# A change to a kernel

A Trainium2 kernel in raw Bass. Each change is traced through the code before it is run; then its result is given, and at the end why.

## The inputs

From the reference program:

~~~python
kernel_name = 'mk_flamingo_gated_d1_seqx_r8_1a7bbb'
~~~

The reference program's inputs, by name, type and shape:

~~~text
x: float32 [16, 64, 512]
ctx_4096: float32 [16, 64, 512]
g_xattn: float32 [1]
g_ffn: float32 [1]
L0_ffn_W_gate: float16 [1792, 512]
L0_ffn_W_up: float16 [1792, 512]
L0_ffn_W_down: float16 [512, 1792]
~~~

## The kernel

This version passes the check below. Parts that the changes do not touch are left out, as marked.

~~~python
import numpy as np
import concourse.bass as bass
import concourse.mybir as mybir
B, L, D = 16, 64, 512
M = 1792
TOP = 8
P = 128
PAIRS = B // 2
KT = D // P
MT = M // P
CH = D // P
EPS = 1e-5
GONE = -3.0e38
SPEC = 1.0 / 64
# ... lines 15 to 28 left out
    last = np.zeros((L, 2))
# ... lines 30 to 32 left out
    even = np.hstack([plain, plain])
# ... lines 34 to 39 left out
    lags = np.vstack([ends.T, 2 * cos(f).T, 2 * cos(f).T, none, 2 * sin(f).T, -2 * sin(f).T])
# ... lines 41 to 48 left out
WHOLE_SPECTRA = (0, 1, 2)
# ... lines 50 to 64 left out
WHOLE_CONSTS = PACKED_MIX0 + 2 * L
# ... lines 66 to 74 left out
    even = np.hstack([cos(f), nyquist, -sin(f[1:])])
# ... lines 76 to 82 left out
    twice = 2 * np.ones((half, 1))
    twice[0] = 1
    plain = np.vstack([twice * cos(f).T, nyquist.T, 2 * cos(f[1:]).T])
    turned = np.vstack([none, -2 * sin(f[1:]).T, none, 2 * sin(f[1:]).T])
    lags = np.vstack([plain, turned]) / (L * SPEC)
# ... lines 88 to 93 left out
    even, even_kv, odd, odd_v, lags, mix_even, mix_odd = spectral_matrices()
# ... lines 95 to 98 left out
def constant_table():
    forward, lags, mix_plain, mix_turned = packed_matrices()
# ... lines 101 to 110 left out
    for n, m in enumerate((mix_plain, mix_turned)):
        for part, v in enumerate(parts(m)):
            col = MIX0 + (2 * n + part) * L
# ... lines 114 to 170 stand in the diff
    for word in ORDER:
# ... lines 172 to 179 stand in the diff
    return next(g for g in GROUPS if p in g)
def ffn_steps(p):
# ... lines 182 to 193 left out
def build(nc, x, ctx, g_xattn, g_ffn, w_gate, w_up, w_down, table, table32, eye, out):
# ... lines 195 to 198 left out
    def sb(name, shape, dt=f32):
        return nc.alloc_sbuf_tensor(name, shape, dt)
    x_sb = sb("x_sb", [P, PAIRS, D])
# ... lines 202 to 206 left out
    consts32 = sb("consts32", [P, WHOLE_CONSTS])
    ident = sb("ident", [P, P])
    minus_half = sb("minus_half", [P, 1])
    warm = sb("warm", [P, 1])
    gates = sb("gates", [P, 2])
    gates_tanh = sb("gates_tanh", [P, 2])
    scales = sb("scales", [P, 2])
    raw_stats = sb("raw_stats", [P, 4, 6])
    mean_var = sb("mean_var", [P, 4, 2])
    var_eps = sb("var_eps", [P, 5])
    rstd = sb("rstd", [P, 5])
    shift = sb("shift", [P, 5])
    normed = sb("normed", [P, 2, D])
    q_hi = sb("q_hi", [P, 2, D], f16)
    q_lo = sb("q_lo", [P, 2, D], f16)
    k_hi = sb("k_hi", [P, 2, D], f16)
    k_lo = sb("k_lo", [P, 2, D], f16)
    v_spec = sb("v_spec", [P, 2, 2, D])
    v_turned = sb("v_turned", [P, 2, 2, D])
    k_spec = sb("k_spec", [P, 2, 2, D])
    prod = sb("prod", [P, 2, D])
    prod_hi = sb("prod_hi", [P, 2, 2, D], f16)
    prod_lo = sb("prod_lo", [P, 2, 2, D], f16)
    top8 = sb("top8", [P, 2, CH, 2, TOP])
    probs = sb("probs", [P, 2, CH, 2, L])
    expo = sb("expo", [P, 2, CH, 2, L])
    expo8 = sb("expo8", [P, 2, CH, 2, TOP])
# ... lines 234 to 239 stand in the diff
    w_lo = sb("w_lo", [P, 2, D], f16)
    mixed = sb("mixed", [P, 4, D])
    mixed_hi = sb("mixed_hi", [P, 2, 4, D], f16)
    mixed_lo = sb("mixed_lo", [P, 2, 4, D], f16)
    xn = sb("xn", [P, D])
# ... lines 245 to 248 left out
    act32 = sb("act32", [P, 2, 4 * P])
    hid32 = sb("hid32", [P, 2, 4 * P])
    hid_hi = sb("hid_hi", [P, 2, MT, P], f16)
    hid_lo = sb("hid_lo", [P, 2, MT, P], f16)
# ... lines 253 to 263 stand in the diff
        return (2 if p == 0 and m == 0 else 6) + b
    def mix_bank(p, b):
        return b if p == 0 else 6
    def gate_bank(p, s):
        return (0, 6, 0, 2)[s] if p == 0 else 2 * ((first_slot(p) + s) % 2)
    def up_bank(p, s):
# ... lines 270 to 272 left out
    sem = nc.alloc_semaphore
    x_loaded = [sem(f"x_loaded{p}") for p in range(PAIRS)]
    ctx_loaded = [sem(f"ctx_loaded{p}") for p in range(PAIRS)]
    whole_first, whole_loaded, packed_loaded = sem("whole_first"), sem("whole_loaded"), sem("packed_loaded")
    packed_mix_loaded = sem("packed_mix_loaded")
# ... lines 278 to 283 stand in the diff
    rstd1, shift1, normed1 = sem("rstd1"), sem("shift1"), sem("normed1")
    raw2, stats2, eps2 = sem("raw2"), sem("stats2"), sem("eps2")
    rstd2, shift2, normed2 = sem("rstd2"), sem("shift2"), sem("normed2")
    k_high, k_low, q_high = sem("k_high"), sem("k_low"), sem("q_high")
    k_spectra, v_spectra, q_spectra = sem("k_spectra"), sem("v_spectra"), sem("q_spectra")
    k_copied, v_copied = sem("k_copied"), sem("v_copied")
    v_turns = sem("v_turns")
    v_moved = {p: sem(f"v_moved{p}") for p in MOVED}
    prod_done, prod_high = sem("prod_done"), sem("prod_high")
    lags_done, top8_done, logits_ready = sem("lags_done"), sem("top8_done"), sem("logits_ready")
    best_ready, exp_done, exp8_done = sem("best_ready"), sem("exp_done"), sem("exp8_done")
    matched, sum_done, inv_ready, masked = sem("matched"), sem("sum_done"), sem("inv_ready"), sem("masked")
    wt_done, w_high, w_spectra = sem("wt_done"), sem("w_high"), sem("w_spectra")
    mixed_done, mixed_high = sem("mixed_done"), sem("mixed_high")
    mix_done, x1_ready = sem("mix_done"), sem("x1_ready")
# ... lines 299 to 306 left out
    split_sems = {(step, v): sem(f"{step}_{'vector' if v else 'pool'}")
                  for step in ("q_lo", "p_lo", "scale", "m_lo", "w_rows_lo", "x_rows_lo") for v in (False, True)}
    order = list(steps_in_order())
    def nth(step, p, n=0):
        return [o for o in order if o[0] == step].index((step, p, n)) + 1
    def last_of(step, p):
        return max(i for i, o in enumerate([o for o in order if o[0] == step]) if o[1] == p) + 1
    def copies(p):
        return p + 2
# ... lines 316 to 319 left out
    def split_count(step, p, n):
        v = on_vector(step, p, n)
        before = [o for o in order if o[0] == step and on_vector(*o) == v]
        return split_sems[step, v], before.index((step, p, n)) + 1
    def rows(b):
        return slice(b * L, (b + 1) * L)
# ... lines 326 to 341 left out
        (first, end), tok = ffn_step(p, s)
# ... lines 343 to 346 left out
        (first, end), _ = ffn_step(p, s)
# ... lines 348 to 367 left out
    def forward32(name):
        col = PACKED0 + PACKED32.index(name) * P if name in PACKED32 else FORWARD32.index(name) * P
        return slice(col, col + P)
# ... lines 371 to 379 left out
    def lag_cols(tile, p, part):
        return tile[:, p % 2, :, part, :] if parts_of(p) == 2 else \
            tile[:, p % 2, :, :, :].rearrange("p c b l -> p (c b) l")
    def lag_sums(tile, p, part):
        return tile[:, p % 2, :, part] if parts_of(p) == 2 else \
            tile[:, p % 2, :, :].rearrange("p c b -> p (c b)")
    def lag_psum(p, part):
        if parts_of(p) == 2:
            return psum[:, lag_bank(p, part), :].rearrange("p (c b l) -> p c b l", c=CH, b=2)[:, :, part, :]
        return psum[:, lag_bank(p, 0), :].rearrange("p (c l) -> p c l", l=L)
    def twice(part):
        return probs[:, :, :, :, :].rearrange("p e c b l -> p (e c b l)")\
# ... lines 392 to 397 stand in the diff
        def _(sp):
            xv = x.rearrange("(n p) d -> p n d", p=P)
            cv = ctx.rearrange("(n p) d -> p n d", p=P)
            def load(tile, view, first, end, loaded):
# ... lines 402 to 464 left out
        def _(pool):
            nc.gpsimd.memset(minus_half[:, :], -0.5).then_inc(const_set, 1)
            def normalisers(source, n, tok, stats_done, eps_done, rstd_done, shift_done, count):
                mean, var = mean_var[tok, source, 0:1], mean_var[tok, source, 1:2]
                pool.wait_ge(stats_done, count)
                nc.gpsimd.tensor_scalar_add(var_eps[tok, n:n + 1], var, EPS).then_inc(eps_done, 1)
# ... lines 471 to 476 stand in the diff
            pool.wait_ge(const_set, 1)
            for step, p, n in order:
# ... lines 479 to 485 stand in the diff
                                            ALU.subtract).then_inc(k_low, 1)
                if step == "q_lo" and mine:
                    pool.wait_ge(q_high, nth("q_hi", p))
                    nc.gpsimd.tensor_tensor(q_lo[:, e, :], normed[:, e, :], q_hi[:, e, :],
                                            ALU.subtract).then_inc(split_sems["q_lo", False], 1)
                if step == "p_lo" and mine:
# ... lines 492 to 497 stand in the diff
                    pool.wait_ge(masked, nth("mask", p, n))
                    nc.gpsimd.tensor_tensor(w, w, lag_sums(inv_total, p, n).unsqueeze(2).broadcast_to(w.shape),
                                            ALU.mult).then_inc(split_sems["scale", False], 1)
                if step == "w_rows_lo" and mine:
# ... lines 502 to 505 left out
                                            ALU.subtract).then_inc(split_sems["w_rows_lo", False], 1)
# ... lines 507 to 509 left out
                                            ALU.subtract).then_inc(split_sems["m_lo", False], 1)
# ... lines 511 to 518 left out
                                            ALU.subtract).then_inc(split_sems["x_rows_lo", False], 1)
# ... lines 520 to 524 left out
        def _(act):
            act.wait_ge(const_set, 1)
            nc.scalar.activation(warm[:, :], minus_half[:, :], ACT.Tanh)
            def normalise(to, p, tok, n, normed_done):
                nc.scalar.activation(to, x_sb[tok, p, :], ACT.Identity, bias=shift[tok, n:n + 1],
                                     scale=rstd[tok, n:n + 1]).then_inc(normed_done, 1)
            for step, p, n in order:
                e = p % 2
                if step == "k_hi":
                    act.wait_ge(ctx_loaded[p], 16)
                    if p - 2 not in WHOLE_SPECTRA:
# ... lines 536 to 575 stand in the diff
                    act.wait_ge(v_copied, copies(p))
                    if p > 2:
                        act.wait_ge(mixed_done, 4 * p - 4)
                    nc.scalar.activation(v_turned[to:to + 32, e, :, :], v_spec[first:first + 32, e, :, :],
# ... lines 580 to 615 left out
                if step == "x_rows_hi":
                    act.wait_ge(normed2, nth("xn", p))
                    if p > 1:
                        act.wait_ge(x_moved[0][1 - e], nth_moved(p - 1))
                    nc.scalar.activation(xn_hi[:, :], xn[:, :], ACT.Copy).then_inc(x_rows_high, 1)
                if step == "x_hi":
                    act.wait_ge(xt_done, nth("xt", p, n))
                    nc.scalar.activation(xt_hi[:, e, :, tokens(p, n)],
                                         psum[:, w_bank(0, 1, n), 0:KT * L].rearrange("p (k t) -> p k t", k=KT),
# ... lines 625 to 630 stand in the diff
                    act.wait_ge(hid_done, ffn_count(p, n))
                    if p >= 2:
                        act.wait_ge(down_step, hidden_free(p, n))
                    nc.scalar.activation(hidden(hid_hi, p, n), hidden32(p, n), ACT.Copy).then_inc(hid_high, 1)
# ... lines 635 to 639 left out
        def _(dve):
            nc.vector.memset(nothing, 0.0).then_inc(nothing_set, 1)
            def layer_stats(n, p, tok, raw_done, stats_done, count):
                nc.vector.bn_stats(raw_stats[tok, n, :], x_sb[tok, p, :]).then_inc(raw_done, 1)
                dve.wait_ge(raw_done, count)
                nc.vector.bn_aggr(mean_var[tok, n, :], raw_stats[tok, n, :]).then_inc(stats_done, 1)
            for step, p, n in order:
                e = p % 2
# ... lines 648 to 656 stand in the diff
                                            ALU.subtract).then_inc(split_sems["q_lo", True], 1)
                if step == "prod":
                    dve.wait_ge(q_spectra, p + 1)
                    dve.wait_ge(k_copied, 2 * p + (n + 1 if p == 0 else 2))
                    if p - 1 in WHOLE_LAGS:
# ... lines 662 to 669 stand in the diff
                                            ALU.subtract).then_inc(split_sems["p_lo", True], 1)
                if step == "max":
                    dve.wait_ge(lags_done, nth("lags", p, n))
                    corr, top = lag_psum(p, n), lag_cols(top8, p, n)
# ... lines 674 to 681 left out
                if step == "sub8":
                    top = lag_cols(top8, p, n)
                    dve.wait_ge(top8_done, nth("max", p, n))
                    nc.vector.tensor_tensor(lag_cols(expo8, p, n), top, top[:, :, 0:1].broadcast_to(top.shape),
# ... lines 686 to 692 stand in the diff
                    if p > 2:
                        dve.wait_ge(w_rows_high, nth("w_rows_hi", p - 2))
                        dve.wait_ge(*split_count("w_rows_lo", p - 2, 0))
                    for c in range(corr.shape[1]):
                        last = nc.vector.match_replace(w[:, c, :], top[:, c, :], corr[:, c, :], GONE)
                    last.then_inc(matched, 1)
                if step == "total":
                    dve.wait_ge(exp8_done, nth("exp8", p, n))
                    nc.vector.tensor_reduce(lag_sums(total, p, n), lag_cols(expo8, p, n), AX.X,
                                            ALU.add).then_inc(sum_done, 1)
# ... lines 703 to 720 stand in the diff
                        dve.wait_ge(w_moved[1][e], nth_moved(p - 2))
                    nc.vector.tensor_tensor(w_lo_rows[:, e, :], weights(p), w_hi_rows[:, e, :],
                                            ALU.subtract).then_inc(split_sems["w_rows_lo", True], 1)
                if step == "mix_prod" and p == 0:
                    m, b = n // 2, n % 2
                    dve.wait_ge(w_spectra, nth("wspec", p, b))
# ... lines 727 to 733 stand in the diff
                    dve.wait_ge(w_spectra, nth("wspec", p))
                    if m == 0:
                        dve.wait_ge(v_copied, copies(p))
# ... lines 737 to 748 left out
                                            ALU.subtract).then_inc(split_sems["m_lo", True], 1)
# ... lines 750 to 765 left out
                if step == "x_rows_lo" and mine:
# ... lines 767 to 769 left out
                    nc.vector.tensor_tensor(xn_lo[:, :], xn[:, :], xn_hi[:, :],
                                            ALU.subtract).then_inc(split_sems["x_rows_lo", True], 1)
                if step == "x_lo":
                    dve.wait_ge(xt_high, nth("x_hi", p, n))
                    nc.vector.tensor_tensor(xt_lo[:, e, :, tokens(p, n)],
                                            psum[:, w_bank(0, 1, n), 0:KT * L].rearrange("p (k t) -> p k t", k=KT),
                                            xt_hi[:, e, :, tokens(p, n)], ALU.subtract).then_inc(xt_low, 1)
                if step == "silu":
                    a = ffn_buffer(act32, p, n)
                    dve.wait_ge(tanh_done, ffn_count(p, n))
                    nc.vector.scalar_tensor_tensor(a, a, 1.0, psum[:, gate_bank(p, n), 0:ffn_cols(p, n)], ALU.add,
                                                   ALU.mult).then_inc(silu_done, 1)
# ... lines 782 to 797 left out
        def _(pe):
# ... lines 799 to 805 left out
            def transform32(banks, name, data):
                for b in range(2):
                    last = nc.tensor.matmul(psum[:, banks[b], :], consts32[rows(b), forward32(name)], data[rows(b), :],
                                            start=True, stop=True)
                return last
# ... lines 811 to 824 left out
            for step, p, n in order:
# ... lines 826 to 833 left out
                if step == "kspec":
                    banks = [k_bank(p, b) for b in range(2)]
                    if p == 0:
# ... lines 837 to 843 stand in the diff
                        pe.wait_ge(packed_loaded, 16)
                        pe.wait_ge(ctx_loaded[p], 16)
                        last = transform32(banks, "values", ctx_sb[:, p, :])
# ... lines 847 to 851 left out
                if step == "vspec":
                    pe.wait_ge(whole_loaded, 16)
                    transform32([v_bank(p, b) for b in range(2)], "odd_v", ctx_sb[:, p, :]).then_inc(v_spectra, 1)
# ... lines 855 to 868 stand in the diff
                        pe.wait_ge(*split_count("q_lo", p, 0))
                        last = transform(banks, "query", q_hi[:, e, :], q_lo[:, e, :])
# ... lines 871 to 879 left out
                if step == "lags" and p > 0 and p in WHOLE_LAGS:
                    pe.wait_ge(prod_done, 2 * p + 2)
                    for c in range(CH):
                        for b in range(2):
                            last = nc.tensor.matmul(psum[:, lag_bank(p, b), (2 * c + b) * L:(2 * c + b + 1) * L],
                                                    prod[:, b, c * P:(c + 1) * P],
                                                    consts32[:, PACKED_LAG0:PACKED_LAG0 + L], start=True, stop=True)
# ... lines 887 to 892 stand in the diff
                        for b in range(2):
                            o = psum[:, lag_bank(p, b), (2 * c + b) * L:(2 * c + b + 1) * L]
# ... lines 895 to 897 left out
                            nc.tensor.matmul(o, high, consts[:, LAG0 + L:LAG0 + 2 * L], start=False, stop=False)
# ... lines 899 to 905 stand in the diff
                        last = nc.tensor.transpose(psum[:, lag_bank(p, n), c * P:(c + 1) * P],
                                                   twice(n)[:, c, :, :].rearrange("p u l -> p (u l)"), ident[:, :])
                    last.then_inc(wt_done, 1)
                if step == "wspec" and p == 0:
# ... lines 910 to 915 stand in the diff
                    last.then_inc(w_spectra, 1)
                if step == "wspec" and p > 0:
# ... lines 918 to 957 left out
                        last.then_inc(mix_done, 1)
                if step == "xt":
                    pe.wait_ge(normed2, nth("xn", p, n))
                    for k in range(KT):
                        last = nc.tensor.transpose(psum[:, w_bank(0, 1, n), k * L:(k + 1) * L],
                                                   xn[rows(n), k * P:(k + 1) * P], ident[rows(n), rows(n)])
                    last.then_inc(xt_done, 1)
                if step == "gate":
                    span, tok = ffn_step(p, n)
                    if p == 0:
                        if n % 2 == 0:
# ... lines 969 to 974 stand in the diff
                        if n == 0:
# ... lines 976 to 984 left out
                if step == "up":
                    span, tok = ffn_step(p, n)
                    if p == 0:
                        if n == 0:
                            pe.wait_ge(up_loaded, 16)
                        if n == 1:
                            pe.wait_ge(mixed_done, nth("mix_prod", 0, 1))
                        if n == 3:
                            pe.wait_ge(hid_done, 2)
                    widen(wu, up_bank(p, n), p, span, tok).then_inc(up_done, 1)
                if step == "down":
# ... lines 996 to 1037 left out
~~~

## The check

Each version is built for the chip and then run in the instruction-level simulator with its race detector on. The run must end, and the outputs must be finite and agree with the reference within bounds. A version can fail by a data race, a semaphore race, a deadlock, NaN or inf, wrong values, a read of memory that it has not written, or a refusal by the build. The simulator fills memory that was never written with NaN and refuses most reads of bytes that still belong to an earlier tile.

## Change 1, to the kernel above

~~~diff
--- before.py
+++ after.py
@@ -114,57 +114,57 @@
             table[:, col:col + L] = v
     return table
 ORDER = """
-warm:0 stats1:0 rstd1:0 kspec:0 q_norm:0 kcopy:0 qspec:0 kcopy:0.1 vspec:0 prod:0 stats1:1 lags:0 vcopy:0 vcopy:0.1
-prod:0.1 rstd1:1 kspec:1 max:0 lags:0.1 warm:0.1 sub:0 kcopy:1 sub8:0 match:0 exp8:0 exp:0 total:0 vcopy:1
-mask:0 max:0.1 kcopy:1.1 scale:0 sub8:0.1 wt:0 stats1:2 exp8:0.1 w_hi:0 match:0.1 gates:0 wspec:0 q_norm:1 total:0.1
-scales:0 sub:0.1 qspec:1 mix_prod:0 exp:0.1 mix_prod:0.2 mix:0 prod:1 mix:0.1 mask:0.1 prod:1.1 residual:0 lags:1 k_hi:3
-scale:0.1 rstd2:0 max:1 wt:0.1 rstd1:2 w_hi:0.1 sub:1 xn:0 wspec:0.1 match:1 k_lo:3 q_norm:2 xt:0 exp:1
-mix_prod:0.1 kspec:2 sub8:1 mix_prod:0.3 exp8:1 mix:0.2 x_hi:0 total:1 kcopy:2 x_lo:0 mix:0.3 mask:1 vcopy:2 gate:0
-scale:1 residual:0.1 kcopy:2.1 w_rows_hi:1 stats1:3 qspec:2 rstd2:0.1 tanh:0 w_t:1 up:0 prod:2 w_rows_lo:1 prod:2.1 turn:1.3
-p_hi:2 silu:0 p_hi:2.1 p_lo:2 gate:0.1 hid:0 xn:0.1 p_lo:2.1 stats1:4 xt:0.1 tanh:0.1 w_t:1.1 x_hi:0.1 silu:0.1
-rstd1:3 lags:2 x_lo:0.1 up:0.1 max:2 rstd1:4 q_norm:3 q_hi:3 gate:0.2 sub:2 q_lo:3 match:2 exp:2 h_hi:0
-wspec:1 sub8:2 kspec:3 mask:2 exp8:2 turn:2.3 tanh:0.2 mix_prod:1 up:0.2 kcopy:3 total:2 mix_prod:1.1 scale:2 kcopy:3.1
-mix_prod:1.2 gate:0.3 h_lo:0 hid:0.1 w_rows_hi:2 mix_prod:1.3 h_hi:0.1 w_t:2 mix:1 silu:0.2 vcopy:3 h_lo:0.1 hid:0.2 w_rows_lo:2
-qspec:3 h_hi:0.2 mix:1.1 tanh:0.3 prod:3 h_lo:0.2 w_t:2.1 load:5 prod:3.1 p_hi:3 up:0.3 residual:1 p_hi:3.1 p_lo:3
-k_hi:4 down:0 turn:3 p_lo:3.1 silu:0.3 hid:0.3 q_norm:4 rstd2:1 wspec:2 h_hi:0.3 lags:3 mix_prod:2 h_lo:0.3 xn:1
-down:0.1 mix_prod:2.1 x_rows_hi:1 max:3 q_hi:4 x_t:1 x_rows_lo:1 down:0.2 turn:3.1 match:3 k_lo:4 k_hi:5 down:0.3 q_lo:4
-sub:3 x_t:1.1 load:6 mix_prod:2.2 exp:3 kspec:4 turn:3.2 mix_prod:2.3 mix:2 sub8:3 mask:3 exp8:3 mix:2.1 kcopy:4
-total:3 stats1:5 scale:3 gate:1 kcopy:4.1 residual:2 rstd1:5 w_rows_hi:3 up:1 vcopy:4 w_t:3 w_rows_lo:3 out:0 tanh:1
-stats1:6 q_norm:5 k_lo:5 gate:1.1 silu:1 turn:3.3 hid:1 rstd2:2 w_t:3.1 load:7 up:1.1 tanh:1.1 rstd1:6 h_hi:1
-silu:1.1 xn:2 stats1:7 h_lo:1 qspec:4 x_rows_hi:2 wspec:3 prod:4 x_t:2 x_rows_lo:2 gate:1.2 hid:1.1 p_hi:4 prod:4.1
-h_hi:1.1 p_lo:4 mix_prod:3 p_hi:4.1 up:1.2 mix_prod:3.1 tanh:1.2 p_lo:4.1 x_t:2.1 m_hi:3 silu:1.2 turn:4 h_lo:1.1 gate:1.3
-hid:1.2 lags:4 mix_prod:3.2 h_hi:1.2 m_lo:3 down:1 m_hi:3.1 max:4 m_hi:3.2 m_lo:3.1 q_norm:6 sub:4 up:1.3 h_lo:1.2
-tanh:1.3 match:4 turn:4.1 down:1.1 m_lo:3.2 q_hi:5 silu:1.3 hid:1.3 kspec:5 mix_prod:3.3 h_hi:1.3 exp:4 h_lo:1.3 gate:2
-m_hi:3.3 sub8:4 mask:4 kcopy:5 m_lo:3.3 down:1.2 exp8:4 vcopy:5 total:4 scale:4 kcopy:5.1 down:1.3 q_lo:5 up:2
-w_rows_hi:4 out:1 tanh:2 w_t:4 w_rows_lo:4 turn:4.2 silu:2 mix:3 hid:2 k_hi:6 mix:3.1 mix:3.2 q_hi:6 k_lo:6
-qspec:5 h_hi:2 w_t:4.1 gate:2.1 prod:5 residual:3 p_hi:5 p_lo:5 up:2.1 tanh:2.1 prod:5.1 turn:4.3 rstd2:3 silu:2.1
-wspec:4 p_hi:5.1 turn:5 gate:2.2 p_lo:5.1 mix_prod:4 hid:2.1 turn:5.1 rstd1:7 mix_prod:4.1 lags:5 m_hi:4 mix_prod:4.2 h_lo:2
-up:2.2 h_hi:2.1 max:5 tanh:2.2 h_lo:2.1 xn:3 silu:2.2 gate:2.3 x_rows_hi:3 hid:2.2 up:2.3 x_t:3 x_rows_lo:3 sub:5
-tanh:2.3 h_hi:2.2 silu:2.3 down:2 k_hi:7 mix_prod:4.3 h_lo:2.2 m_hi:4.1 match:5 q_norm:7 m_lo:4 down:2.1 x_t:3.1 exp:5
-hid:2.3 m_lo:4.1 m_hi:4.2 kspec:6 sub8:5 m_lo:4.2 down:2.2 kcopy:6 mask:5 h_hi:2.3 exp8:5 gate:3 h_lo:2.3 m_hi:4.3
-total:5 vcopy:6 m_lo:4.3 kcopy:6.1 down:2.3 q_lo:6 mix:4 tanh:3 out:2 mix:4.1 scale:5 turn:5.2 mix:4.2 silu:3
-qspec:6 up:3 prod:6 prod:6.1 p_hi:6 w_rows_hi:5 p_lo:6 gate:3.1 hid:3 p_hi:6.1 w_t:5 residual:4 p_lo:6.1 up:3.1
-tanh:3.1 w_rows_lo:5 turn:5.3 silu:3.1 rstd2:4 w_t:5.1 lags:6 hid:3.1 gate:3.2 max:6 k_lo:7 xn:4 h_hi:3 match:6
-up:3.2 x_rows_hi:4 h_lo:3 tanh:3.2 x_t:4 sub:6 x_rows_lo:4 gate:3.3 silu:3.2 exp:6 q_hi:7 hid:3.2 wspec:5 tanh:3.3
-sub8:6 kspec:7 h_hi:3.1 x_t:4.1 mix_prod:5 down:3 h_hi:3.2 h_lo:3.1 silu:3.3 mix_prod:5.1 exp8:6 m_hi:5 total:6 kcopy:7
-mask:6 m_lo:5 up:3.3 kcopy:7.1 down:3.1 scale:6 hid:3.3 mix_prod:5.2 m_hi:5.1 mix_prod:5.3 h_lo:3.2 w_rows_hi:6 gate:4 m_hi:5.2
-w_t:6 q_lo:7 h_hi:3.3 turn:6 down:3.2 m_lo:5.1 tanh:4 h_lo:3.3 vcopy:7 up:4 m_lo:5.2 m_hi:5.3 turn:6.1 m_lo:5.3
-down:3.3 w_rows_lo:6 qspec:7 out:3 mix:5 prod:7 mix:5.1 w_t:6.1 mix:5.2 p_hi:7 gate:4.1 residual:5 turn:6.2 p_lo:7
-store:0 turn:6.3 up:4.1 prod:7.1 rstd2:5 tanh:4.1 silu:4 p_hi:7.1 hid:4 xn:5 wspec:6 p_lo:7.1 x_rows_hi:5 gate:4.2
-mix_prod:6 x_t:5 x_rows_lo:5 silu:4.1 m_hi:6 hid:4.1 h_hi:4 up:4.2 tanh:4.2 mix_prod:6.1 h_lo:4 mix_prod:6.2 m_hi:6.1 m_lo:6
-x_t:5.1 silu:4.2 h_hi:4.1 gate:4.3 hid:4.2 up:4.3 h_lo:4.1 tanh:4.3 mix_prod:6.3 m_hi:6.2 lags:7 silu:4.3 turn:7 m_lo:6.1
-hid:4.3 down:4 max:7 turn:7.1 m_lo:6.2 gate:5 h_hi:4.2 sub8:7 m_hi:6.3 sub:7 match:7 m_lo:6.3 exp:7 down:4.1
-h_hi:4.3 exp8:7 h_lo:4.2 mix:6 mask:7 h_lo:4.3 mix:6.1 total:7 mix:6.2 scale:7 down:4.2 residual:6 w_rows_hi:7 down:4.3
-w_t:7 rstd2:6 up:5 out:4 store:1 w_rows_lo:7 xn:6 tanh:5 gate:5.1 w_t:7.1 silu:5 hid:5 up:5.1 tanh:5.1
-h_hi:5 silu:5.1 h_lo:5 gate:5.2 hid:5.1 h_hi:5.1 x_rows_hi:6 h_lo:5.1 up:5.2 tanh:5.2 x_t:6 turn:7.2 silu:5.2 x_rows_lo:6
-wspec:7 hid:5.2 gate:5.3 x_t:6.1 up:5.3 tanh:5.3 h_hi:5.2 silu:5.3 down:5 mix_prod:7 store:2 h_lo:5.2 mix_prod:7.1 m_hi:7
-hid:5.3 m_lo:7 down:5.1 h_hi:5.3 store:3 turn:7.3 m_hi:7.1 gate:6 mix_prod:7.2 m_lo:7.1 mix_prod:7.3 m_hi:7.2 store:4 down:5.2
-m_lo:7.2 tanh:6 m_hi:7.3 h_lo:5.3 up:6 m_lo:7.3 down:5.3 mix:7 out:5 mix:7.1 mix:7.2 silu:6 gate:6.1 hid:6
-residual:7 up:6.1 tanh:6.1 h_hi:6 silu:6.1 rstd2:7 gate:6.2 hid:6.1 h_lo:6 xn:7 up:6.2 tanh:6.2 x_rows_hi:7 silu:6.2
-h_hi:6.1 x_t:7 gate:6.3 hid:6.2 h_lo:6.1 up:6.3 store:5 tanh:6.3 h_hi:6.2 x_rows_lo:7 silu:6.3 down:6 hid:6.3 h_hi:6.3
-h_lo:6.2 x_t:7.1 down:6.1 h_lo:6.3 down:6.2 down:6.3 gate:7 out:6 store:6 up:7 tanh:7 silu:7 gate:7.1 hid:7
-up:7.1 tanh:7.1 h_hi:7 silu:7.1 h_lo:7 gate:7.2 hid:7.1 h_hi:7.1 h_lo:7.1 up:7.2 tanh:7.2 silu:7.2 gate:7.3 hid:7.2
-up:7.3 h_hi:7.2 tanh:7.3 h_lo:7.2 down:7 silu:7.3 hid:7.3 h_hi:7.3 h_lo:7.3 down:7.1 down:7.2 down:7.3 out:7 store:7
+warm:0 stats1:0 rstd1:0 kspec:0 fold:0 kcopy:0 qspec:0 mean:0 kcopy:0.1 vspec:0 prod:0 prod:0.1 lags:0 vcopy:0
+stats1:1 vcopy:0.1 lags:0.1 max:0 rstd1:1 gates:0 sub:0 kspec:1 kspec:2 sub8:0 match:0 exp:0 exp8:0 q_norm:1
+total:0 scale:0 mask:0 wt:0 w_hi:0 wspec:0 vcopy:1 max:0.1 kcopy:1 sub8:0.1 sub:0.1 stats1:2 exp8:0.1 exp:0.1
+match:0.1 rstd1:2 q_norm:2 kcopy:1.1 vcopy:2 kcopy:2 kcopy:2.1 total:0.1 scale:0.1 mask:0.1 wt:0.1 w_hi:0.1 wspec:0.1 qspec:1
+mix_prod:0 mix_prod:0.2 mix:0 prod:1 prod:1.1 mix:0.1 scales:0 lags:1 residual:0 rstd2:0 qspec:2 prod:2 prod:2.1 max:1
+sub:1 xn:0 match:1 xt:0 exp:1 x_hi:0 k_hi:3 mix_prod:0.1 sub8:1 k_lo:3 mix_prod:0.3 exp8:1 mix:0.2 x_lo:0
+mask:1 mix:0.3 total:1 turn:2.3 stats1:3 scale:1 gate:0 residual:0.1 tanh:0 turn:1.3 rstd2:0.1 w_rows_hi:1 silu:0 up:0
+w_rows_lo:1 xn:0.1 p_hi:2 xt:0.1 w_t:1.1 hid:0 gate:0.1 p_hi:2.1 p_lo:2 k_hi:4 x_hi:0.1 w_t:1 p_lo:2.1 up:0.1
+h_hi:0 x_lo:0.1 tanh:0.1 silu:0.1 h_lo:0 lags:2 hid:0.1 gate:0.2 rstd1:3 max:2 sub8:2 sub:2 exp8:2 h_hi:0.1
+gate:0.3 match:2 exp:2 tanh:0.2 q_norm:3 wspec:1 total:2 tanh:0.3 kspec:3 mask:2 q_hi:3 mix_prod:1 up:0.2 scale:2
+kcopy:3 mix_prod:1.1 mix_prod:1.2 h_lo:0.1 w_rows_hi:2 mix_prod:1.3 kcopy:3.1 mix:1 w_t:2 w_rows_lo:2 silu:0.2 mix:1.1 vcopy:3 hid:0.2
+q_lo:3 w_t:2.1 load:5 stats1:4 up:0.3 h_hi:0.2 residual:1 h_lo:0.2 qspec:3 down:0 rstd2:1 prod:3 prod:3.1 p_hi:3
+silu:0.3 p_hi:3.1 p_lo:3 wspec:2 hid:0.3 xn:1 down:0.1 h_hi:0.3 p_lo:3.1 mix_prod:2 x_rows_hi:1 mix_prod:2.1 turn:3 h_lo:0.3
+x_t:1 mix_prod:2.2 lags:3 mix_prod:2.3 x_rows_lo:1 down:0.2 max:3 rstd1:4 x_t:1.1 load:6 down:0.3 sub:3 sub8:3 exp:3
+match:3 k_lo:4 mix:2 k_hi:5 q_norm:4 mix:2.1 out:0 exp8:3 turn:3.1 stats1:5 kspec:4 total:3 turn:3.2 gate:1
+mask:3 residual:2 scale:3 vcopy:4 up:1 tanh:1 rstd1:5 stats1:6 w_rows_hi:3 silu:1 turn:3.3 rstd2:2 w_t:3 gate:1.1
+hid:1 q_hi:4 w_rows_lo:3 xn:2 gate:1.2 h_hi:1 w_t:3.1 load:7 kcopy:4 h_lo:1 up:1.1 kcopy:4.1 q_lo:4 tanh:1.1
+x_rows_hi:2 silu:1.1 qspec:4 tanh:1.2 x_t:2 x_rows_lo:2 wspec:3 prod:4 up:1.2 k_lo:5 prod:4.1 x_t:2.1 p_hi:4 hid:1.1
+q_norm:5 p_lo:4 silu:1.2 p_hi:4.1 gate:1.3 h_hi:1.1 hid:1.2 p_lo:4.1 mix_prod:3 up:1.3 tanh:1.3 k_hi:6 silu:1.3 h_lo:1.1
+down:1 stats1:7 m_hi:3 h_hi:1.2 rstd1:6 hid:1.3 turn:4 lags:4 h_lo:1.2 h_hi:1.3 down:1.1 max:4 q_hi:5 q_norm:6
+q_lo:5 sub:4 turn:4.1 down:1.2 sub8:4 m_lo:3 mix_prod:3.1 exp8:4 mix_prod:3.2 m_hi:3.1 mix_prod:3.3 exp:4 gate:2 m_lo:3.1
+m_hi:3.2 match:4 turn:4.2 m_lo:3.2 up:2 m_hi:3.3 mask:4 tanh:2 h_lo:1.3 silu:2 m_lo:3.3 down:1.3 total:4 hid:2
+kspec:5 scale:4 out:1 mix:3 kcopy:5 mix:3.1 mix:3.2 h_hi:2 gate:2.1 residual:3 w_rows_hi:4 vcopy:5 w_t:4 w_rows_lo:4
+up:2.1 turn:4.3 rstd2:3 w_t:4.1 tanh:2.1 h_lo:2 kcopy:5.1 silu:2.1 gate:2.2 hid:2.1 xn:3 x_rows_hi:3 qspec:5 wspec:4
+x_t:3 x_rows_lo:3 prod:5 gate:2.3 prod:5.1 p_hi:5 x_t:3.1 tanh:2.2 up:2.2 p_lo:5 p_hi:5.1 silu:2.2 tanh:2.3 h_hi:2.1
+p_lo:5.1 up:2.3 hid:2.2 h_lo:2.1 mix_prod:4 lags:5 h_hi:2.2 silu:2.3 down:2 h_lo:2.2 max:5 rstd1:7 hid:2.3 sub:5
+h_hi:2.3 down:2.1 m_hi:4 sub8:5 mix_prod:4.1 k_lo:6 turn:5 mix_prod:4.2 down:2.2 match:5 h_lo:2.3 exp8:5 exp:5 m_lo:4
+m_hi:4.1 m_hi:4.2 total:5 down:2.3 m_lo:4.1 turn:5.1 gate:3 mask:5 k_hi:7 m_lo:4.2 out:2 q_norm:7 mix_prod:4.3 up:3
+m_hi:4.3 tanh:3 m_lo:4.3 silu:3 kspec:6 scale:5 mix:4 mix:4.1 w_rows_hi:5 mix:4.2 turn:5.2 gate:3.1 w_t:5 w_rows_lo:5
+residual:4 q_hi:6 w_t:5.1 vcopy:6 hid:3 q_lo:6 up:3.1 kcopy:6 rstd2:4 tanh:3.1 gate:3.2 kcopy:6.1 silu:3.1 xn:4
+qspec:6 tanh:3.2 wspec:5 h_hi:3 prod:6 up:3.2 h_lo:3 mix_prod:5 p_hi:6 x_rows_hi:4 hid:3.1 p_lo:6 mix_prod:5.1 x_t:4
+h_hi:3.1 gate:3.3 silu:3.2 turn:5.3 x_rows_lo:4 up:3.3 hid:3.2 prod:6.1 h_hi:3.2 h_lo:3.1 down:3 x_t:4.1 mix_prod:5.2 p_hi:6.1
+m_hi:5 h_lo:3.2 store:0 tanh:3.3 down:3.1 m_hi:5.1 silu:3.3 p_lo:6.1 hid:3.3 h_hi:3.3 m_lo:5 turn:6 lags:6 down:3.2
+max:6 h_lo:3.3 m_lo:5.1 down:3.3 sub8:6 gate:4 out:3 sub:6 mix_prod:5.3 exp:6 gate:4.1 match:6 q_hi:7 m_hi:5.2
+exp8:6 tanh:4 m_lo:5.2 up:4 turn:6.1 silu:4 k_lo:7 m_hi:5.3 up:4.1 mask:6 tanh:4.1 total:6 turn:6.2 hid:4
+scale:6 silu:4.1 turn:6.3 kspec:7 m_lo:5.3 hid:4.1 mix:5 h_hi:4 mix:5.1 q_lo:7 w_rows_hi:6 mix:5.2 h_hi:4.1 gate:4.2
+w_t:6 residual:5 w_rows_lo:6 vcopy:7 w_t:6.1 up:4.2 rstd2:5 tanh:4.2 kcopy:7 silu:4.2 store:1 h_lo:4 kcopy:7.1 gate:4.3
+h_lo:4.1 hid:4.2 up:4.3 xn:5 x_rows_hi:5 qspec:7 h_hi:4.2 wspec:6 x_t:5 x_rows_lo:5 prod:7 down:4 p_hi:7 x_t:5.1
+tanh:4.3 p_lo:7 silu:4.3 mix_prod:6 down:4.1 h_lo:4.2 hid:4.3 m_hi:6 mix_prod:6.1 mix_prod:6.2 m_lo:6 down:4.2 prod:7.1 mix_prod:6.3
+p_hi:7.1 h_hi:4.3 p_lo:7.1 gate:5 m_hi:6.1 m_hi:6.2 m_lo:6.1 m_hi:6.3 turn:7 lags:7 h_lo:4.3 up:5 max:7 tanh:5
+m_lo:6.2 silu:5 m_lo:6.3 down:4.3 hid:5 mix:6 out:4 mix:6.1 sub8:7 mix:6.2 exp8:7 h_hi:5 gate:5.1 residual:6
+turn:7.1 h_lo:5 sub:7 gate:5.2 rstd2:6 match:7 exp:7 tanh:5.1 up:5.1 tanh:5.2 mask:7 silu:5.1 total:7 up:5.2
+hid:5.1 scale:7 silu:5.2 w_rows_hi:7 gate:5.3 hid:5.2 h_hi:5.1 w_t:7 w_rows_lo:7 xn:6 up:5.3 h_lo:5.1 x_rows_hi:6 w_t:7.1
+down:5 tanh:5.3 turn:7.2 silu:5.3 x_rows_lo:6 x_t:6 hid:5.3 down:5.1 h_hi:5.2 store:2 turn:7.3 h_lo:5.2 x_t:6.1 wspec:7
+h_hi:5.3 h_lo:5.3 down:5.2 store:3 mix_prod:7 m_hi:7 m_lo:7 down:5.3 gate:6 out:5 mix_prod:7.1 mix_prod:7.2 m_hi:7.1 gate:6.1
+tanh:6 m_lo:7.1 m_hi:7.2 silu:6 mix_prod:7.3 m_lo:7.2 up:6 m_hi:7.3 m_lo:7.3 mix:7 hid:6 mix:7.1 h_hi:6 mix:7.2
+tanh:6.1 gate:6.2 residual:7 silu:6.1 up:6.1 rstd2:7 tanh:6.2 silu:6.2 h_lo:6 xn:7 up:6.2 hid:6.1 h_hi:6.1 h_lo:6.1
+gate:6.3 hid:6.2 up:6.3 tanh:6.3 x_rows_hi:7 silu:6.3 down:6 h_hi:6.2 hid:6.3 x_t:7 x_rows_lo:7 h_hi:6.3 h_lo:6.2 x_t:7.1
+down:6.1 h_lo:6.3 store:4 store:5 down:6.2 gate:7 down:6.3 tanh:7 silu:7 up:7 out:6 store:6 gate:7.1 hid:7
+up:7.1 tanh:7.1 silu:7.1 gate:7.2 hid:7.1 up:7.2 tanh:7.2 h_hi:7 silu:7.2 h_lo:7 gate:7.3 hid:7.2 up:7.3 tanh:7.3
+h_hi:7.1 silu:7.3 down:7 h_hi:7.2 h_lo:7.1 h_lo:7.2 hid:7.3 down:7.1 h_hi:7.3 h_lo:7.3 down:7.2 down:7.3 out:7 store:7
 store_half:7
 """.split()
 def steps_in_order():
@@ -172,8 +172,8 @@
         step, _, rest = word.partition(":")
         pair, _, part = rest.partition(".")
         yield step, int(pair), int(part or 0)
-ON_VECTOR = (("scale", 0, 0), ("scale", 0, 1),)
-WARM_UP = ((9, 4, None), (9, 7, 2))
+ON_VECTOR = ()
+WARM_UP = ((9, 4, None),)
 def on_vector(step, p, n):
     return (step, p, n) in ON_VECTOR
 def group_of(p):
@@ -234,6 +234,8 @@
     total = sb("total", [P, 2, CH, 2])
     inv_total = sb("inv_total", [P, 2, CH, 2])
     w_whole = v_turned[:, 0, :, :]
+    even_scaled = sb("even_scaled", [P, P])
+    q_mean = sb("q_mean", [P, 2])
     w_hi_rows = sb("w_hi_rows", [P, 2, D], f16)
     w_lo_rows = sb("w_lo_rows", [P, 2, D], f16)
     w_hi = sb("w_hi", [P, 2, D], f16)
@@ -253,11 +255,14 @@
     nothing = hid_lo[:, 1, 0:4, :].rearrange("p a t -> p (a t)")
     psum = nc.alloc_psum_tensor("psum", [P, 8, 512], f32)
     def k_bank(p, b):
-        return (0 if p == 0 else 4) + b
+        return (3, 7)[b] if p == 2 else (0 if p == 0 else 4) + b
+    def k_banks(p):
+        first, last = k_bank(p, 0), k_bank(p, 1)
+        return slice(first, last + 1, last - first)
     def v_bank(p, b):
         return (2 if p == 0 else 4) + b
     def q_bank(p, b):
-        return (6 if p == 0 else 4) + b
+        return (0, 5)[b] if p == 2 else (6 if p == 0 else 4) + b
     def lag_bank(p, b):
         return b if p == 0 else 4
     def w_bank(p, m, b):
@@ -278,6 +283,7 @@
     consts_loaded = sem("consts_loaded")
     gates_loaded, ident_loaded = sem("gates_loaded"), sem("ident_loaded")
     gate_loaded, up_loaded, down_loaded = sem("gate_loaded"), sem("up_loaded"), sem("down_loaded")
+    even_ready, mean_ready, mean_copied = sem("even_ready"), sem("mean_ready"), sem("mean_copied")
     const_set, nothing_set = sem("const_set"), sem("nothing_set")
     tanh_gates, scales_ready = sem("tanh_gates"), sem("scales_ready")
     raw1, stats1, eps1 = sem("raw1"), sem("stats1"), sem("eps1")
@@ -392,6 +398,12 @@
             .rearrange("p (c b u l) -> p c b u l", c=CH, b=2, u=2)[:, :, part, :, :]
     def weights(p):
         return probs[:, p % 2, :, :, :].rearrange("p c b l -> p (c b l)")
+    def k_spectrum(p):
+        return act32 if p == 0 else k_spec[:, p % 2, :, :]
+    def v_spectrum(p):
+        return hid32 if p == 0 else v_spec[:, p % 2, :, :]
+    def unmatched(p, n):
+        return mixed[:, n, 0:CH * L].rearrange("p (c l) -> p c l", c=CH) if p == 0 else lag_cols(probs, p, n)
     outv = out.rearrange("(n p) d -> p n d", p=P)
     with nc.Block() as block:
         @block.sync
@@ -471,6 +483,8 @@
                 pool.wait_ge(eps_done, count)
                 nc.gpsimd.tensor_tensor(rstd[tok, n:n + 1], var_eps[tok, n:n + 1], minus_half[tok, :],
                                         ALU.pow).then_inc(rstd_done, 1)
+                if shift_done is None:
+                    return
                 pool.wait_ge(rstd_done, count)
                 nc.gpsimd.tensor_scalar(shift[tok, n:n + 1], mean, rstd[tok, n:n + 1], -1.0, ALU.mult,
                                         ALU.mult).then_inc(shift_done, 1)
@@ -479,7 +493,8 @@
                 e = p % 2
                 mine = not on_vector(step, p, n)
                 if step == "rstd1":
-                    normalisers(e, e, slice(0, P), stats1, eps1, rstd1, shift1, p + 1)
+                    normalisers(e, e, slice(0, P), stats1, eps1, rstd1,
+                               shift1 if p > 0 else None, p + 1)
                 if step == "k_lo":
                     pool.wait_ge(k_high, nth("k_hi", p))
                     nc.gpsimd.tensor_tensor(k_lo[:, e, :], ctx_sb[:, p, :], k_hi[:, e, :],
@@ -492,6 +507,12 @@
                     pool.wait_ge(prod_high, nth("p_hi", p, n))
                     nc.gpsimd.tensor_tensor(prod_lo[:, e, n, :], prod[:, n, :], prod_hi[:, e, n, :],
                                             ALU.subtract).then_inc(split_sems["p_lo", False], 1)
+                if step == "scale" and p == 0:
+                    w = lag_cols(expo, p, n)
+                    pool.wait_ge(inv_ready, nth("total", p, n))
+                    pool.wait_ge(exp_done, nth("exp", p, n))
+                    nc.gpsimd.tensor_tensor(w, w, lag_sums(inv_total, p, n).unsqueeze(2).broadcast_to(w.shape),
+                                            ALU.mult).then_inc(split_sems["scale", False], 1)
                 if step == "scale" and p > 0:
                     w = lag_cols(probs, p, n)
                     pool.wait_ge(inv_ready, nth("total", p, n))
@@ -536,40 +557,41 @@
                         act.wait_ge(k_spectra, p - 1)
                     nc.scalar.activation(k_hi[:, e, :], ctx_sb[:, p, :], ACT.Copy).then_inc(k_high, 1)
                 if step == "q_norm":
-                    act.wait_ge(shift1, p + 1)
-                    if p >= 2 and p - 2 in WHOLE_SPECTRA:
+                    act.wait_ge(shift1, p)
+                    if p > 2 and p - 2 in WHOLE_SPECTRA:
                         act.wait_ge(q_spectra, p - 1)
                     if p >= 2 and p - 2 not in WHOLE_SPECTRA:
                         act.wait_ge(*split_count("q_lo", p - 2, 0))
                     normalise(normed[:, e, :], p, slice(0, P), e, normed1)
                 if step == "q_hi":
-                    act.wait_ge(normed1, p + 1)
+                    act.wait_ge(normed1, p)
                     if p - 2 not in WHOLE_SPECTRA:
                         act.wait_ge(q_spectra, p - 1)
                     nc.scalar.activation(q_hi[:, e, :], normed[:, e, :], ACT.Copy).then_inc(q_high, 1)
+                if step == "mean":
+                    act.wait_ge(mean_ready, 1)
+                    nc.scalar.activation(q_mean[:, :], psum[:, 5, 0:2], ACT.Copy).then_inc(mean_copied, 1)
                 if step == "kcopy" and p == 0:
                     act.wait_ge(k_spectra, 1)
-                    nc.scalar.activation(k_spec[:, e, n, :], psum[:, k_bank(p, n), :], ACT.Copy,
+                    nc.scalar.activation(k_spectrum(p)[:, n, :], psum[:, k_bank(p, n), :], ACT.Copy,
                                          scale=SPEC).then_inc(k_copied, 1)
                 if step == "vcopy" and p == 0:
                     act.wait_ge(v_spectra, 1)
-                    nc.scalar.activation(v_spec[:, e, n, :], psum[:, v_bank(p, n), :], ACT.Copy,
+                    nc.scalar.activation(v_spectrum(p)[:, n, :], psum[:, v_bank(p, n), :], ACT.Copy,
                                          scale=SPEC).then_inc(v_copied, 1)
                 if step == "vcopy" and p > 0:
                     act.wait_ge(k_spectra, p + 1)
-                    if p >= 2:
+                    if p > 2:
                         act.wait_ge(mixed_done, 4 * p - 4)
                     if p > 2:
                         act.wait_ge(*turned(p - 2))
-                    nc.scalar.activation(v_spec[:, e, :, :], psum[:, k_bank(p, 0):k_bank(p, 1) + 1, :], ACT.Copy,
+                    nc.scalar.activation(v_spec[:, e, :, :], psum[:, k_banks(p), :], ACT.Copy,
                                          scale=SPEC).then_inc(v_copied, 1)
                 if step == "kcopy" and p > 0:
                     act.wait_ge(k_spectra, p + 1)
-                    if p == 2:
-                        act.wait_ge(mixed_done, 4)
-                    if p >= 2:
+                    if p > 2:
                         act.wait_ge(prod_done, 2 * p - 2)
-                    nc.scalar.activation(k_spec[rows(n), e, :, :], psum[0:L, k_bank(p, 0):k_bank(p, 1) + 1, :], ACT.Copy,
+                    nc.scalar.activation(k_spec[rows(n), e, :, :], psum[0:L, k_banks(p), :], ACT.Copy,
                                          scale=SPEC).then_inc(k_copied, 1)
                 if step == "turn" and p not in MOVED:
                     to, first = TURNS[n]
@@ -625,6 +647,8 @@
                                          ACT.Copy).then_inc(xt_high, 1)
                 if step == "tanh":
                     act.wait_ge(gate_done, ffn_count(p, n))
+                    if p == 0 and n < 2:
+                        act.wait_ge(mixed_done, 4)
                     nc.scalar.activation(ffn_buffer(act32, p, n), psum[:, gate_bank(p, n), 0:ffn_cols(p, n)], ACT.Tanh,
                                          scale=0.5).then_inc(tanh_done, 1)
                 if step == "h_hi":
@@ -648,9 +672,16 @@
                 mine = on_vector(step, p, n)
                 if step == "stats1":
                     dve.wait_ge(x_loaded[p], 16)
-                    if p >= 2:
-                        dve.wait_ge(normed1, p - 1)
+                    if p == 2:
+                        dve.wait_ge(mean_ready, 1)
+                    if p > 2:
+                        dve.wait_ge(normed1, p - 2)
                     layer_stats(e, p, slice(0, P), raw1, stats1, p + 1)
+                if step == "fold":
+                    dve.wait_ge(rstd1, 1)
+                    dve.wait_ge(whole_first, 16)
+                    nc.vector.tensor_scalar(even_scaled[:, :], consts32[:, forward32("even")], rstd[:, 0:1], None,
+                                            ALU.mult).then_inc(even_ready, 1)
                 if step == "q_lo" and mine:
                     dve.wait_ge(q_high, nth("q_hi", p))
                     nc.vector.tensor_tensor(q_lo[:, e, :], normed[:, e, :], q_hi[:, e, :],
@@ -662,8 +693,14 @@
                         dve.wait_ge(lags_done, last_of("lags", p - 1))
                     elif p > 0:
                         dve.wait_ge(*split_count("p_lo", p - 1, n))
-                    nc.vector.tensor_tensor(prod[:, n, :], psum[:, q_bank(p, n), :], k_spec[:, e, n, :],
-                                            ALU.mult).then_inc(prod_done, 1)
+                    if p == 0:
+                        dve.wait_ge(mean_copied, 1)
+                        nc.vector.scalar_tensor_tensor(prod[:, n, :], psum[:, q_bank(p, n), :], q_mean[:, n:n + 1],
+                                                       k_spectrum(p)[:, n, :], ALU.subtract,
+                                                       ALU.mult).then_inc(prod_done, 1)
+                    else:
+                        nc.vector.tensor_tensor(prod[:, n, :], psum[:, q_bank(p, n), :], k_spectrum(p)[:, n, :],
+                                                ALU.mult).then_inc(prod_done, 1)
                 if step == "p_lo" and mine:
                     dve.wait_ge(prod_high, nth("p_hi", p, n))
                     nc.vector.tensor_tensor(prod_lo[:, e, n, :], prod[:, n, :], prod_hi[:, e, n, :],
@@ -686,7 +723,7 @@
                                             ALU.subtract).then_inc(best_ready, 1)
                 if step == "match":
                     corr, top = lag_psum(p, n), lag_cols(top8, p, n)
-                    w = twice(n)[:, :, 0, :] if p == 0 else lag_cols(probs, p, n)
+                    w = unmatched(p, n)
                     dve.wait_ge(top8_done, nth("max", p, n))
                     if p in (1, 2):
                         dve.wait_ge(wt_done, 2)
@@ -703,18 +740,15 @@
                     dve.wait_ge(sum_done, nth("total", p, n))
                     nc.vector.reciprocal(lag_sums(inv_total, p, n), lag_sums(total, p, n)).then_inc(inv_ready, 1)
                 if step == "mask":
-                    w, to = (twice(n)[:, :, 0, :], lag_cols(expo, p, n)) if p == 0 else (lag_cols(probs, p, n),) * 2
+                    w, weight = unmatched(p, n), lag_cols(expo, p, n)
+                    to = [twice(n)[:, :, m, :] for m in range(2)] if p == 0 else [lag_cols(probs, p, n)]
+                    if p == 0:
+                        dve.wait_ge(*split_count("scale", p, n))
                     dve.wait_ge(exp_done, nth("exp", p, n))
                     dve.wait_ge(matched, nth("match", p, n))
-                    nc.vector.scalar_tensor_tensor(to, w, GONE, lag_cols(expo, p, n), ALU.is_equal,
-                                                   ALU.mult).then_inc(masked, 1)
-                if step == "scale" and p == 0:
-                    to = twice(n)
-                    dve.wait_ge(inv_ready, nth("total", p, n))
-                    dve.wait_ge(masked, nth("mask", p, n))
-                    nc.vector.tensor_tensor(to, lag_cols(expo, p, n).unsqueeze(2).broadcast_to(to.shape),
-                                            lag_sums(inv_total, p, n).unsqueeze(2).unsqueeze(3).broadcast_to(to.shape),
-                                            ALU.mult).then_inc(split_sems["scale", True], 1)
+                    for o in to:
+                        last = nc.vector.scalar_tensor_tensor(o, w, GONE, weight, ALU.is_equal, ALU.mult)
+                    last.then_inc(masked, 1)
                 if step == "w_rows_lo" and mine:
                     dve.wait_ge(w_rows_high, nth("w_rows_hi", p))
                     if p > 2:
@@ -727,7 +761,7 @@
                     if m == 1:
                         dve.wait_ge(v_copied, b + 1)
                     nc.vector.scalar_tensor_tensor(mixed[:, n, :], psum[:, w_bank(p, m, b), :], MIX_UP,
-                                                   (k_spec, v_spec)[m][:, e, b, :], ALU.mult, ALU.mult)\
+                                                   (k_spectrum, v_spectrum)[m](p)[:, b, :], ALU.mult, ALU.mult)\
                       .then_inc(mixed_done, 1)
                 if step == "mix_prod" and p > 0:
                     m, b = n // 2, n % 2
@@ -837,7 +871,10 @@
                         pe.wait_ge(whole_first, 16)
                         pe.wait_ge(ctx_loaded[0], 16)
                         last = transform32(banks, "even_kv", ctx_sb[:, p, :])
-                    if p > 1:
+                    if p == 2:
+                        pe.wait_ge(v_copied, 2)
+                        pe.wait_ge(prod_done, 2)
+                    if p > 2:
                         pe.wait_ge(matched, last_of("match", p - 1))
                         pe.wait_ge(logits_ready, last_of("sub", p - 1))
                     if p > 0 and p in WHOLE_SPECTRA:
@@ -855,14 +892,24 @@
                 if step == "qspec":
                     banks = [q_bank(p, b) for b in range(2)]
                     if p == 0:
-                        pe.wait_ge(whole_first, 16)
-                        pe.wait_ge(normed1, 1)
-                        last = transform32(banks, "even", normed[:, e, :])
+                        pe.wait_ge(even_ready, 1)
+                        pe.wait_ge(stats1, 1)
+                        pe.wait_ge(x_loaded[0], 16)
+                        for b in range(2):
+                            last = nc.tensor.matmul(psum[:, 5, b:b + 1], even_scaled[rows(b), :], mean_var[rows(b), e, 0:1],
+                                                    start=True, stop=True)
+                        last.then_inc(mean_ready, 1)
+                        for b in range(2):
+                            last = nc.tensor.matmul(psum[:, banks[b], :], even_scaled[rows(b), :], x_sb[rows(b), p, :],
+                                                    start=True, stop=True)
+                    elif p == 2:
+                        pe.wait_ge(prod_done, 4)
+                        pe.wait_ge(x1_ready, nth("residual", 0))
                     else:
                         pe.wait_ge(v_copied, copies(p))
                         pe.wait_ge(k_copied, 2 * p + 2)
                     if p > 0 and p in WHOLE_SPECTRA:
-                        pe.wait_ge(normed1, p + 1)
+                        pe.wait_ge(normed1, p)
                         last = transform32(banks, "query", normed[:, e, :])
                     if p not in WHOLE_SPECTRA:
                         pe.wait_ge(consts_loaded, 16)
@@ -887,6 +934,9 @@
                     last.then_inc(lags_done, 1)
                 if step == "lags" and p not in WHOLE_LAGS:
                     pe.wait_ge(consts_loaded, 16)
+                    if p == 2:
+                        pe.wait_ge(matched, last_of("match", 1))
+                        pe.wait_ge(logits_ready, last_of("sub", 1))
                     for b in range(2):
                         pe.wait_ge(*split_count("p_lo", p, b))
                     for c in range(CH):
@@ -899,7 +949,7 @@
                             last = nc.tensor.matmul(o, low, consts[:, LAG0:LAG0 + L], start=False, stop=True)
                     last.then_inc(lags_done, 1)
                 if step == "wt":
-                    pe.wait_ge(*split_count("scale", p, n))
+                    pe.wait_ge(masked, nth("mask", p, n))
                     pe.wait_ge(logits_ready, nth("sub", p, n))
                     pe.wait_ge(ident_loaded, 16)
                     for c in range(CH):
@@ -910,6 +960,9 @@
                     pe.wait_ge(w_high, nth("w_hi", p, n))
                     pe.wait_ge(v_copied, n + 1)
                     pe.wait_ge(prod_done, n + 1)
+                    if n == 1:
+                        pe.wait_ge(v_copied, copies(2))
+                        pe.wait_ge(k_copied, 6)
                     for m, name in enumerate(("even", "odd")):
                         last = nc.tensor.matmul(psum[:, w_bank(p, m, n), :], consts32[rows(m), forward32(name)],
                                                 w_whole[rows(m), n, :], start=True, stop=True)
@@ -969,6 +1022,7 @@
                             pe.wait_ge(xt_low, nth("x_lo", p, n // 2))
                         if n == 0:
                             pe.wait_ge(gate_loaded, 16)
+                            pe.wait_ge(prod_done, 5)
                         if n >= 2:
                             pe.wait_ge(hid_done, 1)
                     else:
~~~

### Trace

1. The diff, hunk by hunk.
- ORDER: `q_norm:0` and `warm:0.1` go; `fold:0` and `mean:0` come; many steps move. `ON_VECTOR = ()`, and `WARM_UP` keeps one entry.
- New SBUF `even_scaled` [128,128] and `q_mean` [128,2]. Pair 2 gets K banks 3 and 7 and Q banks 0 and 5. New semaphores `even_ready`, `mean_ready`, `mean_copied`.
- Pair 0 spectra move to `act32` and `hid32`; its match buffer moves to `mixed[:, n, 0:256]`.
- Pool: no shift for pair 0; a new scale in `expo`. ACT: normed1/shift1 counts drop by one, `mean` is added, several waits become `p > 2`, and `tanh` waits `mixed_done`.
- DVE: fold, new prod, match, mask. PE: qspec:0 rewritten, with new waits in kspec:2, qspec:2, lags:2, wspec:0.1 and gate:0.

2. Do the normalisation counts agree? For p=0 `if shift_done is None: return` skips one increment, so rstd1:1 makes shift1=1 and rstd1:7 makes it 7. q_norm waits `shift1, p`: 1, 2, ..., 7. ORDER lists q_norm 1 to 7 ascending, so normed1 equals p after q_norm:p. qspec:1 waits 1 and q_hi:7 waits 7. Counts hold. Residual and the sync program are left out, so any normed1 wait there is unseen.

3. Are statistics overwritten early? stats1:2 rewrites slot 0 after `mean_ready, 1`, whose matmul waited `even_ready`, so fold has read `rstd[:, 0:1]` by then. stats1:3 waits normed1 1 (q_norm:1), and stats1:7 waits 5 (q_norm:5). Each is the previous user of its slot.

4. Is the algebra right? `even_scaled` is the even matrix times rstd per token. PE computes its product with x, and with mean in columns 0 and 1 of bank 5. prod is `(psum - q_mean[:, n:n+1]) * k`, which is the spectrum of (x - mean)·rstd times K. The operands are one PSUM tensor, one SBUF tensor and a [P,1] scalar, which is legal. Fold waits rstd1 and whole_first; PE waits even_ready, stats1 and x_loaded; ACT waits mean_ready; prod waits mean_copied. Every new byte has a writer before its reader.

5. Does bank 5 hold two row tiles? The mean matmuls use rows 0–63, then 64–127, and both write bank 5, in columns 0 and 1. The Trainium skill's PSUM page warns that different row tiles in one bank and quadrant can collide on silicon, with wrong sums at one or two columns. These are two instructions on one engine, to disjoint columns, each with its own start. Whether the simulator models that collision is not shown; it stays a possible weakness. The next writer of bank 5 is kspec:1, behind lags:0 in PE order; prod:0 had waited mean_copied. The exact pair 0 lags wait is left out.

6. Pair 2 banks. kspec:2 writes 3 and 7. Bank 3 held vspec b=1, released by v_copied 2; bank 7 held Q b=1, released by prod_done 2. `k_banks(2)` is slice(3, 8, 4), which gives 3 and 7; pairs 1 and 3 to 7 get 4 and 5. The next writer is wspec:0.1, to 3 and 7. It waits v_copied 4 (vcopy 0, 0.1, 1, 2) and k_copied 6 (kcopy:2.1 is sixth). ACT lists those copies before w_hi:0.1, and none needs wspec:0.1, so there is no cycle.

7. qspec:2 writes 0 and 5. Bank 0 was last mix_bank(0,0), released by `x1_ready` at residual:0. Bank 5 was Q of pair 1, released by prod_done 4. gate:0 reuses bank 0 after `prod_done, 5`, which is prod:2. lags:2 in bank 4 waits match:1 and sub:1. kspec:3 waits match:2, behind lags:2 and p_lo:2.1, hence behind prod:2.1's read of bank 5. DVE has residual:0 before prod:2, and residual:0 needs mix and the earlier scales:0, so the queues advance.

8. Do the borrowed buffers survive? `act32` and `hid32` are read last by the four mix_prod:0 steps. tanh:0 and tanh:0.1 wait mixed_done 4, which is all of them; later tanh steps follow on ACT, and hid follows silu. `mixed[:, 1, 0:256]` is read by mask:0.1; mix_prod:0.1 overwrites it only after wspec:0.1, behind wt:0.1 and masked 2. k_spec slot 0 is first written by kcopy:2 now, so its dropped waits protect nothing in k_spec.

9. Softmax chain. scale:0 on Pool waits inv_ready and exp_done, and multiplies `expo` [128,4,64] in place by a broadcast of [128,4]; all SBUF. mask waits the scale count (1, then 2), exp and match, then writes both duplicates; the last increments masked. wt waits masked 1, then 2. match:1 overwrites probs only after wt_done 2. total:2 rewrites inv_total slot 0 after mask:0.1 on DVE, which waited for Pool. The chain is closed.

10. What leaves with vcopy:2's `mixed_done, 4`? v_spec slot 0 has no pair 0 data any more. But `w_whole = v_turned[:, 0, :, :]` is read by wspec:0.1, and pair 2's turned values go to v_turned slot 0. Formerly v_copied 4 implied mixed_done 4; now vcopy:2 runs before w_hi:0.1. For an ACT turn:2.3, x_hi:0 stands ahead of it and waits xt_done; PE runs xt:0 after wspec:0.1, and matmuls complete in program order, so w_whole is finished with. If MOVED covers pair 2, its transfer and waits are in left-out lines, and a transfer waiting on v_copied alone would be exposed. The printed text does not decide it.

11. Other places. `split_count` and `nth` follow the new ORDER, and all scale steps are on Pool. The q_norm waits are right: q_norm:3 needs q_spectra 2, and q_norm:4 needs 3. q_norm:2 writes a slot nothing used before. SBUF grows by 520 bytes per partition.

12. Weighing. No printed line yields a certain failure. The riskiest new access is vcopy:2 and what follows it into v_turned slot 0 while w_whole lives there; x_hi:0's wait on xt_done closes it for work in ACT order, and the unseen transfer leaves a possible data race. The shared row-tile bank is the smaller doubt. The forecast is that the version passes, with a data race as the main alternative.

Verdict before the run: it passes the check (chance of passing: 64 in 100).

### Result

The version failed with a data race.

~~~text
PsumBankConflict: PSUM bank conflict (core 0): PE WRITE(psum) and the earlier PE WRITE(psum) both use PSUM bank 5, partitions 0-31, and nothing orders them: the earlier instruction is PE instruction #12 and engine PE is only synchronized with PE instructions through #0. PSUM collision: two Tensor Engine matmuls from different row tiles (stationary operands at SBUF partitions 0 and 64, tiling mode 64x128) write the same PSUM bank quadrant (partitions 0-127 and 0-127) without ordering. The PE array runs different row tiles of one tiling mode concurrently; on trn2 this is NRT error 1004 (PSUM_COLLISION) at 4 or more fp32 columns per matmul and silently wrong sums at 1-2 columns.
Prior Instruction I-1810 :  PE Matmult wait:S[x_loaded0]>=16 out=[dt.float32@psum_set+2560:[[4096, 128], [1, 1]]] in=[dt.float32@mean_var_set:[[8, 64], [1, 1]], dt.float32@even_scaled_set:[[128, 64], [1, 128]]] start_tensor_calc=True stop_tensor_calc=True tile_size=(64, 128) tile_position=(0, 0) 
Current Instruction I-1811 :  PE Matmult out=[dt.float32@psum_set+2561:[[4096, 128], [1, 1]]] in=[dt.float32@mean_var_set+512:[[8, 64], [1, 1]], dt.float32@even_scaled_set+8192:[[128, 64], [1, 128]]] start_tensor_calc=True stop_tensor_calc=True tile_size=(64, 128) tile_position=(64, 0)  update:S[mean_ready]++1
~~~

## Trying a fix

Step 5 found it: I-1810, stationary rows from partition 0, and I-1811, from partition 64, write bank 5 at +2560 and +2561 unordered. The repair can order them; a `mean_ready` wait between them does, so both readers must count 2. No other bank then needs to be free.

~~~diff
--- before.py
+++ after.py
@@ -570,5 +570,5 @@
                     nc.scalar.activation(q_hi[:, e, :], normed[:, e, :], ACT.Copy).then_inc(q_high, 1)
                 if step == "mean":
-                    act.wait_ge(mean_ready, 1)
+                    act.wait_ge(mean_ready, 2)
                     nc.scalar.activation(q_mean[:, :], psum[:, 5, 0:2], ACT.Copy).then_inc(mean_copied, 1)
                 if step == "kcopy" and p == 0:
@@ -674,5 +674,5 @@
                     dve.wait_ge(x_loaded[p], 16)
                     if p == 2:
-                        dve.wait_ge(mean_ready, 1)
+                        dve.wait_ge(mean_ready, 2)
                     if p > 2:
                         dve.wait_ge(normed1, p - 2)
@@ -897,7 +897,8 @@
                         pe.wait_ge(x_loaded[0], 16)
                         for b in range(2):
-                            last = nc.tensor.matmul(psum[:, 5, b:b + 1], even_scaled[rows(b), :], mean_var[rows(b), e, 0:1],
-                                                    start=True, stop=True)
-                        last.then_inc(mean_ready, 1)
+                            if b == 1:
+                                pe.wait_ge(mean_ready, 1)
+                            nc.tensor.matmul(psum[:, 5, b:b + 1], even_scaled[rows(b), :], mean_var[rows(b), e, 0:1],
+                                             start=True, stop=True).then_inc(mean_ready, 1)
                         for b in range(2):
                             last = nc.tensor.matmul(psum[:, banks[b], :], even_scaled[rows(b), :], x_sb[rows(b), p, :],
~~~

The second mean matmul starts only after the first has completed, so the two row tiles never write bank 5 together. Its own increment is ordered after the wait for 1, and both readers wait for 2, so no semaphore race or deadlock arises. No memory is added. The remaining risk is a fault hidden by the early stop, chiefly a left-out transfer into `v_turned` slot 0 while `w_whole` is live. Chance of passing: 66 in 100.

The patched version passed the check.

The run confirms that the wait on `mean_ready` between the mean matmuls, with both readers counting 2, removes the reported conflict; the patched version was not run on a chip. The patch cures the fault and keeps the change whole. It gives up the overlap of the two matmuls and holds PE until the first completes. Separate banks for the two columns would be another way to mend it, if a second bank is free at that point. The run did not show any hidden fault in the `v_turned` transfer that the forecast feared, a guess at left-out lines.

## Why change 1 failed

The deciding rule is in the Trainium skill's PSUM page: different row tiles may not access one bank at the same time, and software must order them. Disjoint columns do not help.

Before the change the two row tiles of this step were kept apart by their banks. `qspec` for p == 0 called `transform32`, whose `psum[:, banks[b], :]` gave each row tile a bank of its own.

On a chip. It would be harmed: at one column per matmul both the page and the message give silently wrong sums.

The trace in hindsight. Step 5 found the exact place and named the right rule, then set it aside: "These are two instructions on one engine, to disjoint columns, each with its own start." None of those facts is an exemption, and the one-to-two-column case on the page is this one. The step then turned to whether the simulator models the collision, and step 12 ranked it as "the smaller doubt". Step 12's "No printed line yields a certain failure" does not hold: `rows(b)` and the constant bank 5 were both printed, with no wait between the two matmuls.

Step 12's main alternative, `v_turned` slot 0 beside `w_whole`, is not what the message reports. The patched version left it untouched and passed, so the check found no race there; the printed lines do not show what orders the transfer, if there is one.

To carry over. When a change adds matmuls from different row tiles of one tiling mode, such as the two 64-partition halves of the contraction, check that their outputs share no PSUM bank and quadrant or that a wait or an explicit drain orders them; disjoint columns and one engine's queue order do not protect two such row tiles in one bank and quadrant.
